# A change to a kernel

A Trainium2 kernel in Tile. Each change is traced through the code before it is run; then its result is given, and at the end why.

## The inputs

From the reference program:

~~~python
kernel_name = 'mk_adj_resnorm_d1_adj_256_054488'
def setup_inputs(seed: int = 0):
    np.random.seed(seed)
    _w = jnp.asarray
    def _rec_inputs():
        import jax
        import jax.numpy as jnp
        _gk = jax.random.key(seed)
        x = -7.109e-05 + 0.9999 * jax.random.normal(jax.random.fold_in(_gk, 1), (8, 2048, 256), jnp.float32)
        _a = jax.random.bernoulli(jax.random.fold_in(_gk, 2), 0.00390625, (2048, 2048))
        _a = jnp.logical_or(_a, jnp.swapaxes(_a, -1, -2))
        _a = jnp.logical_or(_a, jnp.eye(2048, dtype=bool))
        adj = _a.astype(jnp.int32)
        return x, adj
    x, adj = _rec_inputs()
    def _L0_gnn_setup():
        import jax, jax.numpy as jnp
        import numpy as np
        EPS = 1e-05
        def _layernorm(x, g, b):
            mu = jnp.mean(x, axis=-1, keepdims=True)
            var = jnp.mean(jnp.square(x - mu), axis=-1, keepdims=True)
            return (x - mu) * jax.lax.rsqrt(var + EPS) * g + b
        key = jax.random.key(seed)
        ks = jax.random.split(key, 8)
        F, N, C, H = (4096, 64, 256, 8)
        x = jax.random.normal(ks[0], (F, N, C), dtype=jnp.float32)
        adj = jax.random.randint(ks[1], (N, N), 0, 2, dtype=jnp.int32)
        adj = jnp.maximum(adj, jnp.eye(N, dtype=jnp.int32))
        s = 1.0 / np.sqrt(C)
        w_qkv = jax.random.normal(ks[2], (C, 3 * C), dtype=jnp.float32) * s
        w1 = jax.random.normal(ks[3], (C, C), dtype=jnp.float32) * s
        b1 = jnp.zeros((C,), dtype=jnp.float32)
        w2 = jax.random.normal(ks[4], (C, C), dtype=jnp.float32) * s
        b2 = jnp.zeros((C,), dtype=jnp.float32)
        ln1_g = jnp.ones((C,), jnp.float32)
        ln1_b = jnp.zeros((C,), jnp.float32)
        ln2_g = jnp.ones((C,), jnp.float32)
        ln2_b = jnp.zeros((C,), jnp.float32)
        return {'x': x, 'adj': adj, 'w_qkv': w_qkv, 'ln1_g': ln1_g, 'ln1_b': ln1_b, 'ln2_g': ln2_g, 'ln2_b': ln2_b, 'w1': w1, 'b1': b1, 'w2': w2, 'b2': b2}
    _L0_gnn_all = _L0_gnn_setup()
    _L0_gnn_in = {k: v for k, v in _L0_gnn_all.items() if k in ('w_qkv', 'ln1_g', 'ln1_b', 'ln2_g', 'ln2_b', 'w1', 'b1', 'w2', 'b2', )}
    del _L0_gnn_all
    return {
        "x": x,
        "adj": adj,
        "L0_gnn_w_qkv": _L0_gnn_in["w_qkv"],
        "L0_gnn_ln1_g": _L0_gnn_in["ln1_g"],
        "L0_gnn_ln1_b": _L0_gnn_in["ln1_b"],
        "L0_gnn_ln2_g": _L0_gnn_in["ln2_g"],
        "L0_gnn_ln2_b": _L0_gnn_in["ln2_b"],
        "L0_gnn_w1": _L0_gnn_in["w1"],
        "L0_gnn_b1": _L0_gnn_in["b1"],
        "L0_gnn_w2": _L0_gnn_in["w2"],
        "L0_gnn_b2": _L0_gnn_in["b2"],
    }
~~~

## The kernel

This version passes the check below. Parts that the changes do not touch are left out, as marked.

~~~python
import math
from collections import deque
from contextlib import ExitStack
import concourse.bass as bass
import concourse.tile as tile
from concourse import mybir
from concourse._compat import with_exitstack
from concourse.masks import make_identity
F32 = mybir.dt.float32
BF16 = mybir.dt.bfloat16
I32 = mybir.dt.int32
I8 = mybir.dt.int8
F8 = mybir.dt.float8e5
AF = mybir.ActivationFunctionType
ALU = mybir.AluOpType
AX = mybir.AxisListType
P = 128
H = 8
D = 32
CH = 512
EPS = 1e-5
SUM_MIN = 1e-25
SUM_MAX = 1e19
BANK, MORE, WAIT, TURNED, ROOM, INPUTS = -1, -2, -3, -4, -5, -10
STEP, UNIT, TURN, KEPT = 2200, 1024, 1400, 2200
MASKED = -57344.0
CODE = -5.0
BIG = 2.0 ** 64
LOWEST = -3.0e38
def stats(nc, small, t, mhalf):
    st = small.tile([P, nc.vector.BN_STATS_DIM], F32, name="st")
    nc.vector.bn_stats(st, t)
    mv = small.tile([P, nc.vector.BN_AGGR_DIM], F32, name="mv")
    nc.vector.bn_aggr(mv, st)
    rs = small.tile([P, 1], F32, name="rs")
    nc.gpsimd.tensor_scalar(rs, mv[:, 1:2], EPS, 1.0, op0=ALU.add, op1=ALU.mult)
    nc.gpsimd.tensor_tensor(rs, rs, mhalf, ALU.pow)
    return mv, rs
def in_columns(nc, out, lhsT, rhs, start, stop):
    for r in range(0, P, D):
        nc.tensor.matmul(out[r:r + D], lhsT[:, r:r + D], rhs, start=start, stop=stop)
def normalize(nc, dst, t, mv, rs):
    nc.vector.tensor_scalar(dst, t, mv[:, 0:1], rs, op0=ALU.subtract, op1=ALU.mult)
@with_exitstack
def fast_path(ctx, tc, cst, x, adj, out, RS):
    nc = tc.nc
    F, N, C = x.shape
    NCK, TPC, MB = N // CH, CH // P, N // P
    LD = 3
    dp = ctx.enter_context(tc.tile_pool(name="dp", bufs=1, space=bass.MemoryType.DRAM))
    mkp = ctx.enter_context(tc.tile_pool(name="mkp", bufs=MB // 2 + 1))
    ld = ctx.enter_context(tc.tile_pool(name="ld", bufs=LD))
    kp = ctx.enter_context(tc.tile_pool(name="kp", bufs=3 * NCK - 1))
    qp = ctx.enter_context(tc.tile_pool(name="qp", bufs=4))
    vp = ctx.enter_context(tc.tile_pool(name="vp", bufs=3 * NCK - 1))
    pp = ctx.enter_context(tc.tile_pool(name="pp", bufs=12))
    work = ctx.enter_context(tc.tile_pool(name="work", bufs=1))
    yp = ctx.enter_context(tc.tile_pool(name="yp", bufs=2))
    op = ctx.enter_context(tc.tile_pool(name="op", bufs=1))
    small = ctx.enter_context(tc.tile_pool(name="small", bufs=4))
    ps_s = [ctx.enter_context(tc.tile_pool(name=f"ps_s{i}", bufs=1, space=bass.MemoryType.PSUM)) for i in range(3)]
    ps_x = [ctx.enter_context(tc.tile_pool(name=f"ps_x{i}", bufs=1, space=bass.MemoryType.PSUM)) for i in range(2)]
    ctx.enter_context(tc.manual_schedule())
    ident, identb, wqkv, w1s, w2s = cst["ident"], cst["identb"], cst["wqkv"], cst["w1s"], cst["w2s"]
    state = {"pair": 0, "side": None, "turn": 0, "turned": False, "holder": None, "tails": 0, "credit": 0}
    def columns(out, lhsT, rhs, start, stop):
        state["credit"] -= 4 * out.shape[-1]
        in_columns(nc, out, lhsT, rhs, start, stop)
    def transposes(ps, src, ident=ident):
        state["credit"] -= TURN
        for j, s in enumerate(src):
            nc.tensor.transpose(ps[:, j * P:(j + 1) * P], s, ident)
    def score_pair():
        i = state["pair"]
        state["pair"] = (i + 1) % 3
        return ps_s[i].tile([P, 2, CH], F32, name=f"s{i}")
    def bank(dt=F32):
        shape = [P, CH] if dt == F32 else [P, 2, CH]
        if state["side"] is not None:
            i = 1 - state["side"]
            return ps_x[i].tile(shape, dt, name=f"x{i}")
        i = state["turn"]
        state["turn"] = (i + 1) % 5
        pool = ps_s[i] if i < 3 else ps_x[i - 3]
        return pool.tile(shape, dt, name=f"s{i}" if i < 3 else f"x{i - 3}")
    live = [None] * LD
    def take(shape, dt):
        live.pop(0)
        live.append(ld.tile(shape, dt, name="in"))
        return live[-1]
    def give(t):
        live[:] = [None if u is t else u for u in live]
    MD = dp.tile([NCK, MB // 2, P, 2 * CH // 4], I32, name="md")
    MK = {}
    def words(mask):
        return mask.rearrange("p b q -> p (b q)").bitcast(I32)
    def mask_piece(t, qc, k):
        MK[t, qc, k] = mkp.tile([P, 2, CH], F8, name="mask")
        return MK[t, qc, k]
    def mask_blocks(qc, mc, cv, to=None):
        for half in range(2):
            yield BANK
# ... lines 103 to 114 left out
    def load_mask(f, qc, k):
        nc.sync.dma_start(words(mask_piece(f, qc, k)), MD[qc, k])
    QT, KT, V, XT = {}, {}, {}, {}
    XD = [dp.tile([NCK, P, 2, CH], F32, name=f"xd{f}") for f in range(F)]
    def queries(f, c, xT):
        for g in range(2):
            yield from channels(QT, qp, "qT", (f, c, g), xT, g * P)
    def turn_rows(xc, xT):
        for a in range(2):
            yield BANK
            ps = bank()
            transposes(ps, [xc[:, j, a * P:(a + 1) * P] for j in range(TPC)])
            nc.scalar.copy(xT[:, a, :], ps)
    def turn(f, c):
        yield INPUTS - 2
        xc, xT = take([P, TPC, C], F32), take([P, 2, CH], F32)
        nc.sync.dma_start(xc, x[f, c * CH:(c + 1) * CH, :].rearrange("(j p) c -> p j c", p=P))
        yield 5
        yield from turn_rows(xc, xT)
        give(xc)
        yield 1
        nc.sync.dma_start(XD[f][c], xT)
        XT[f, c] = xT
        give(xT)
    def channels(store, pool, name, key, xT, k0):
        yield BANK
        ps = bank()
        for a in range(2):
            if a:
                yield MORE
            columns(ps, wqkv[:, a, k0:k0 + P], xT[:, a, :], start=(a == 0), stop=(a == 1))
        store[key] = pool.tile([P, CH], F32, name=name)
        nc.scalar.copy(store[key], ps)
    def reload(f, c):
        while (f, c) not in XT:
            yield 1
        yield INPUTS - 1
        xT = take([P, 2, CH], F32)
        nc.sync.dma_start(xT, XD[f][c])
        yield 5
        return xT
    def project(f, c, g, xT=None):
        if xT is None:
            xT = yield from reload(f, c)
            while len(KT) < (2 * f + g) * NCK + c:
                yield 1
        yield from channels(KT, kp, "kT", (f, c, g), xT, C + g * P)
        yield BANK
        ps = bank()
        for j in range(TPC):
            if j:
                yield MORE
            for a in range(2):
                columns(ps[:, j * P:(j + 1) * P], xT[:, a, j * P:(j + 1) * P],
                        wqkv[:, a, 2 * C + g * P:2 * C + (g + 1) * P], start=(a == 0), stop=(a == 1))
        v = vp.tile([P, TPC, P], F32, name="v")
        nc.scalar.copy(v, ps.rearrange("p (j c) -> p j c", c=P))
        V[f, c, g] = v
        give(xT)
    PT, O, OT, RC, DT = {}, {}, {}, {}, {}
    def scores(item):
        f, qc, g, mb = item
        pt = PT[item] = pp.tile([P, 4, CH], F32, name="p")
        ps2 = [score_pair() for _ in range(2)]
        for half in (1, 0):
            for j in range(2):
                r = D * (2 * half + j)
                nc.tensor.matmul(ps2[half][:, j, :], KT[f, mb // TPC, g][r:r + D, (mb % TPC) * P:(mb % TPC + 1) * P],
                                 QT[f, qc, g][r:r + D, :], start=True, stop=True)
        for half, ps in enumerate(ps2):
            nc.vector.tensor_tensor(pt[:, 2 * half:2 * half + 2, :], ps,
                                    MK[f, qc, mb // 2][:, mb % 2, None, :].to_broadcast([P, 2, CH]), ALU.add)
    def exponentials(item):
        nc.scalar.activation(PT[item], PT[item], AF.Exp, scale=1.0 / math.sqrt(D))
    LAST = MB - 1
    def values(item):
        f, qc, g, mb = item
        grp = (f, qc, g)
        if mb == 0:
            i = state["side"]
            O[grp] = ps_x[i].tile([P, CH], F32, name=f"x{i}")
        for h in range(4):
            r = D * h
            nc.tensor.matmul(O[grp][r:r + D, :], V[f, mb // TPC, g][:, mb % TPC, r:r + D], PT[item][:, h, :],
                             start=(mb == 0), stop=(mb == LAST))
        if mb == LAST:
            OT[grp] = op.tile([P, CH], F32, name=f"oT{g}")
            nc.scalar.copy(OT[grp], O.pop(grp))
    POOLED = (0, 3, 6, 8, 10, 12, 14)
    MOVED = ((1, 4, 7, 11), (2, 5, 9, 13))
    ALONE = 15
    ENDED = MB - 5
    SUM = 4
    def add_up(item):
        f, qc, g, mb = item
        for chain in MOVED:
            if mb in chain[1:] and not ((f, qc, g) == items[-1][:3] and mb >= ENDED):
                nc.gpsimd.dma_start(PT[f, qc, g, chain[0]], PT.pop(item), accum_op=ALU.add)
        if mb in POOLED[1:] and not ((f, qc, g) == items[-1][:3] and mb >= ENDED):
            first = PT[f, qc, g, POOLED[0]]
            nc.gpsimd.tensor_tensor(first, first, PT.pop(item), ALU.add)
    def norm(t, per=1):
        mv = small.tile([P, TPC, nc.vector.BN_AGGR_DIM], F32, name="mv")
        for j in range(TPC):
            st = small.tile([P, nc.vector.BN_STATS_DIM], F32, name="st")
            nc.vector.bn_stats(st, t[:, j, :])
            nc.vector.bn_aggr(mv[:, j, :], st)
            if j % per == per - 1:
                yield 1
        rs = small.tile([P, TPC], F32, name="rs")
        nc.gpsimd.tensor_scalar(rs, mv[:, :, 1], EPS, 1.0, op0=ALU.add, op1=ALU.mult)
        nc.gpsimd.tensor_tensor(rs, rs, cst["mhalf"], ALU.pow)
        nb = small.tile([P, TPC], F32, name="nb")
        nc.gpsimd.tensor_tensor(nb, mv[:, :, 0], rs, ALU.mult)
        nc.gpsimd.tensor_scalar(nb, nb, -1.0, 1.0, op0=ALU.mult, op1=ALU.mult)
        yield 2
        for j in range(TPC):
            nc.scalar.activation(t[:, j, :], t[:, j, :], AF.Identity, bias=nb[:, j:j + 1], scale=rs[:, j:j + 1])
            if j % per == per - 1:
                yield 1
    def rows(v):
        return v[:, None, :].to_broadcast([P, TPC, C])
    def denominator(f, qc, g, ready):
        grp = (f, qc, g)
        blocks = [ALONE, MOVED[0][0], POOLED[0], MOVED[1][0]]
        late = {2: ready - 1, 3: ready}
        if (f, qc, g) == items[-1][:3]:
            blocks = [POOLED[0], 11, 12, MOVED[0][0], 13, 14, MOVED[1][0], 15]
            late = {n: len(items) - k for n, k in ((2, 2), (3, 1), (4, 1), (5, 0), (6, 0), (7, 0))}
        yield BANK
        ps = bank()
        for n, block in enumerate(blocks):
            if n:
                yield MORE
            while state["now"] < late.get(n, 0):
                yield WAIT
            term = PT.pop((f, qc, g, block))
            state["credit"] -= 4 * CH
            for h in range(4):
                r = D * h
                nc.tensor.matmul(ps[r:r + D, :], cst["halves"][:, g, :], term[:, h, :], start=(n == 0), stop=(n == len(blocks) - 1))
        if g == 0:
            DT[f, qc] = op.tile([P, CH], F32, name="dT")
            nc.scalar.copy(DT[f, qc], ps)
            return
        dT = DT.pop((f, qc))
        nc.vector.tensor_tensor(dT, ps, dT, ALU.add)
        yield 1
        yield BANK
        ps = bank()
        transposes(ps, [dT[:, j::TPC] for j in range(TPC)])
        rc = RC[f, qc] = op.tile([P, TPC, H], F32, name="rc")
        den = ps.rearrange("p (j c) -> p j c", c=P)[:, :, ::D // 2]
        nc.vector.reciprocal(rc, den)
        nc.vector.tensor_tensor(RS[:, 0], RS[:, 0], den, ALU.add)
        nc.vector.tensor_tensor(RS[:, 1], RS[:, 1], den, ALU.min)
        begin = items.index((f, qc, g, LAST)) + SUM + 2
        start(begin, outcome(f, qc) if (f, qc) != (F - 1, NCK - 1) else finish(f, qc), begin)
    def outcome(f, qc):
        yield ROOM
        state["tails"] += 1
        xin = x[f, qc * CH:(qc + 1) * CH, :].rearrange("(p j) c -> p j c", p=P)
        y = yp.tile([P, TPC, C], F32, name="y")
        yield from divide(f, qc, y)
        nc.gpsimd.dma_start(y, xin, accum_op=ALU.add)
        begin = items.index((f, qc, 1, LAST)) + SUM + 2
        if (f, qc) == (F - 1, NCK - 2):
            xb = take([P, TPC, C], F32)
            nc.sync.dma_start(xb, xin)
            start(begin + 8, tail(f, qc, y, xin, 2, xb), begin + 11)
        else:
            start(begin + 10, tail(f, qc, y, xin), begin + 26)
    def divide(f, qc, y):
        rc = RC.pop((f, qc))
        for gg in range(2):
            oT = OT.pop((f, qc, gg))
            yield BANK
            ps = bank()
            transposes(ps, [oT[:, j::TPC] for j in range(TPC)])
            nc.vector.tensor_tensor(y[:, :, gg * P:(gg + 1) * P].rearrange("p j (h d) -> p j h d", d=D),
                                    ps.rearrange("p (j h d) -> p j h d", h=4, d=D),
                                    rc[:, :, gg::2, None].to_broadcast([P, TPC, 4, D]), ALU.mult)
    def tail(f, qc, y, xin, per=1, xb=None):
        yield from norm(y, per)
        yield from feed_forward(y)
        if xb is not None:
            nc.gpsimd.tensor_tensor(xb, xb, rows(cst["be2r"]), ALU.add)
        yield 1
        z = y
        yield from norm(z, per)
        nc.gpsimd.tensor_tensor(z, z, rows(cst["g2r"]), ALU.mult)
        yield 1
        nc.gpsimd.tensor_tensor(z, z, rows(cst["be2r"]) if xb is None else xb, ALU.add)
        yield 1
        if xb is None:
            nc.gpsimd.dma_start(z, xin, accum_op=ALU.add)
            yield 7
        yield from norm(z, per)
        nc.sync.dma_start(out[f, qc * CH:(qc + 1) * CH, :].rearrange("(p j) c -> p j c", p=P), z)
        state["tails"] -= 1
    def half_stats(t):
        mv = small.tile([P, 2, nc.vector.BN_AGGR_DIM], F32, name="mv")
        for j in range(2):
            st = small.tile([P, nc.vector.BN_STATS_DIM], F32, name="st")
            nc.vector.bn_stats(st, t[:, j, :])
            nc.vector.bn_aggr(mv[:, j, :], st)
        rs = small.tile([P, 2], F32, name="rs")
        nc.gpsimd.tensor_scalar(rs, mv[:, :, 1], EPS, 1.0, op0=ALU.add, op1=ALU.mult)
        nc.gpsimd.tensor_tensor(rs, rs, cst["mhalf"][:, 0:2], ALU.pow)
        return mv, rs
    def half_norm(t, mv, rs):
        nb = small.tile([P, 2], F32, name="nb")
        nc.vector.scalar_tensor_tensor(nb, mv[:, :, 0], -1.0, rs, op0=ALU.mult, op1=ALU.mult)
        for j in range(2):
            nc.scalar.activation(t[:, j, :], t[:, j, :], AF.Identity, bias=nb[:, j:j + 1], scale=rs[:, j:j + 1])
    def half_rows(h, y, xr, xb, yT, hT, dst):
        own = slice(2 * h, 2 * h + 2)
        q = slice(2 * h * P, 2 * (h + 1) * P)
        y, xr, xb = y[:, own], xr[:, own], xb[:, own]
        def row2(v):
            return v[:, None, :].to_broadcast([P, 2, C])
        nc.vector.tensor_tensor(y, y, xr, ALU.add)
        if h:
            yield
        found = half_stats(y)
        yield
        half_norm(y, *found)
        nc.gpsimd.tensor_tensor(xr, y, row2(cst["g1r"]), ALU.mult)
        nc.gpsimd.tensor_tensor(xr, xr, row2(cst["be1b2r"]), ALU.add)
        yield
        ps = bank()
        transposes(ps, [y[:, j, a * P:(a + 1) * P] for a in range(2) for j in range(2)])
        for a in range(2):
            nc.scalar.activation(yT[:, a, q], ps[:, a * 2 * P:(a + 1) * 2 * P], AF.Identity,
                                 bias=cst["be1c"][:, a:a + 1], scale=cst["g1c"][:, a:a + 1])
        yield
        ps = bank()
        for d in range(2):
            for a in range(2):
                columns(ps[:, d * 2 * P:(d + 1) * 2 * P], w1s[:, a, d * P:(d + 1) * P], yT[:, a, q], start=(a == 0), stop=(a == 1))
            nc.scalar.activation(hT[:, d, q], ps[:, d * 2 * P:(d + 1) * 2 * P], AF.Relu, bias=cst["b1s"][:, d:d + 1], scale=1.0)
        yield
        ps = bank()
        for j in range(2):
            for d in range(2):
                columns(ps[:, j * C:(j + 1) * C], hT[:, d, (2 * h + j) * P:(2 * h + j + 1) * P], w2s[:, d, :],
                        start=(d == 0), stop=(d == 1))
        z = y
        nc.vector.tensor_tensor(z, ps.rearrange("p (b c) -> p b c", c=C), xr, ALU.add)
        found = half_stats(z)
        yield
        half_norm(z, *found)
        yield
        nc.vector.tensor_tensor(z, z, row2(cst["g2r"]), ALU.mult)
        nc.vector.tensor_tensor(z, z, xb, ALU.add)
        found = half_stats(z)
        yield
        half_norm(z, *found)
        nc.sync.dma_start(dst[:, own], z)
    def finish(f, qc):
        y = yp.tile([P, TPC, C], F32, name="y")
        xr, xb = state["rows"]
        yield from divide(f, qc, y)
        yT, hT = (work.tile([P, 2, CH], F32, name=n) for n in ("turned", "hT"))
        dst = out[f, qc * CH:(qc + 1) * CH, :].rearrange("(p j) c -> p j c", p=P)
        both = [half_rows(h, y, xr, xb, yT, hT, dst) for h in range(2)]
        while both:
            for e in list(both):
                if next(e, both) is both:
                    both.remove(e)
            yield 1
    def feed_forward(y):
        yield TURNED
        state["turned"] = True
        yT = work.tile([P, 2, CH], F32, name="turned")
        for a in range(2):
            yield BANK
            ps = bank()
            transposes(ps, [y[:, j, a * P:(a + 1) * P] for j in range(TPC)])
            nc.scalar.activation(yT[:, a, :], ps, AF.Identity, bias=cst["be1c"][:, a:a + 1], scale=cst["g1c"][:, a:a + 1])
        yield 1
        nc.gpsimd.tensor_tensor(y, y, rows(cst["g1r"]), ALU.mult)
        yield 1
        nc.gpsimd.tensor_tensor(y, y, rows(cst["be1b2r"]), ALU.add)
        hT = work.tile([P, 2, CH], F32, name="hT")
        for d in range(2):
            yield BANK
            ps = bank()
            for a in range(2):
                if a:
                    yield MORE
                columns(ps, w1s[:, a, d * P:(d + 1) * P], yT[:, a, :], start=(a == 0), stop=(a == 1))
            nc.scalar.activation(hT[:, d, :], ps, AF.Relu, bias=cst["b1s"][:, d:d + 1], scale=1.0)
        state["turned"] = False
        yield 1
        z = y
        for jj in range(0, TPC, 2):
            yield BANK
            ps = bank()
            for j in range(jj, jj + 2):
                if j > jj:
                    yield MORE
                for d in range(2):
                    columns(ps[:, (j - jj) * C:(j - jj + 1) * C], hT[:, d, j * P:(j + 1) * P], w2s[:, d, :],
                            start=(d == 0), stop=(d == 1))
            nc.vector.tensor_tensor(z[:, jj:jj + 2, :], ps.rearrange("p (b c) -> p b c", c=C), z[:, jj:jj + 2, :], ALU.add)
    fill = []
    def start(t, gen, due):
        fill.append([t, gen, 1, due])
        fill.sort(key=lambda e: e[3])
    def resume(e, t):
        e[2] = next(e[1], None)
        state["holder"] = e if e[2] in (MORE, WAIT) else None if state["holder"] is e else state["holder"]
        if e[2] is None:
            fill.remove(e)
        elif e[2] > 0:
            e[0] = t + e[2]
    def advance(t, finish=False):
        state["credit"] = min(max(state["credit"], 0) + STEP, KEPT)
        state["now"] = t
        free = not state["holder"]
        def more():
            if state["holder"] and state["holder"][2] == WAIT:
                return False
            due = [e[3] for e in fill if e[2] == BANK and e[0] <= t or e is state["holder"]]
            return finish or state["credit"] >= UNIT or min(due) <= t
        if state["holder"]:
            resume(state["holder"], t)
            while state["holder"] and more():
                resume(state["holder"], t)
        inputs = True
        for e in list(fill):
            while e[2] is not None and e[0] <= t and e is not state["holder"]:
                if e[2] == BANK:
                    if not free or not more():
                        break
                    free = False
                elif e[2] < INPUTS:
                    inputs = inputs and not any(u is not None for u in live[:INPUTS - e[2]])
                    if not inputs:
                        break
                elif e[2] == TURNED and state["turned"] or e[2] == ROOM and state["tails"] == 2:
                    break
                resume(e, t)
            while e is state["holder"] and more():
                resume(e, t)
    items = [(f, qc, g, mb) for f in range(F) for qc in range(NCK) for g in range(2) for mb in range(MB)]
    LEAD = 2
    FRAME = 2 * NCK * MB
    def ask(f, c):
        xT = yield from reload(f, c)
        yield from queries(f, c, xT)
        give(xT)
    NEXT = {1: [(turn, 0)], 2: [(ask, 1)], 20: [(turn, 1)], 34: [(ask, 2)], 40: [(project, 0, 0)], 50: [(turn, 2)],
            60: [(project, 1, 0)], 66: [(ask, 3)], 72: [(turn, 3)], 80: [(project, 2, 0)], 98: [(ask, 0)], 100: [(project, 3, 0)],
            104: [(project, 0, 1)], 108: [(project, 1, 1)], 112: [(project, 2, 1)], 116: [(project, 3, 1)]}
    def begin():
        todo = deque((qc, c) for qc in range(NCK) for c in range(NCK))
        rows, cols = [], deque()
        def fetch():
            if todo:
                qc, c = todo.popleft()
                t = pp.tile([P, 4, CH], F32, name="p").bitcast(I32)
                nc.sync.dma_start(t, adj[qc * CH:(qc + 1) * CH, c * CH:(c + 1) * CH].rearrange("(j p) m -> p j m", p=P))
                cols.append((qc, c, t))
        for c in range(NCK):
            rows.append(pp.tile([P, 4, CH], F32, name="p"))
            xc = rows[c][:, 0:2, :].rearrange("p a (b c) -> p (a b) c", c=C)
            nc.sync.dma_start(xc, x[0, c * CH:(c + 1) * CH, :].rearrange("(j p) c -> p j c", p=P))
            fetch()
        fetch()
        while cols:
            qc, c, col = cols.popleft()
            if c % 2 == 0:
                two = pp.tile([P, 4, CH], F32, name="p").rearrange("p a q -> p (a q)").bitcast(BF16)
            cv = two[:, c % 2 * TPC * CH:(c % 2 + 1) * TPC * CH].rearrange("p (j m) -> p j m", m=CH)
            for half, what in enumerate((CODE, MASKED)):
                part = slice(half * 2 * P, (half + 1) * 2 * P)
                nc.vector.tensor_scalar(cv[:, :, part], col[:, :, part], 0.0, what, op0=ALU.is_le, op1=ALU.mult)
            fetch()
            xT = rows[c][:, 2:4, :]
            if qc == 0:
                yield from turn_rows(rows[c][:, 0:2, :].rearrange("p a (b c) -> p (a b) c", c=C), xT)
                nc.sync.dma_start(XD[0][c], xT)
                XT[0, c] = xT
                if c == 0:
                    yield from queries(0, 0, xT)
                yield from project(0, c, 0, xT)
            elif qc == 1:
                yield from project(0, c, 1, xT)
            if qc and c % 2 == 0:
                out4 = take([P, 4, 2, CH], F8)
                give(out4)
            yield from mask_blocks(qc, c, cv, [out4[:, c % 2 * 2 + i] for i in range(2)] if qc else None)
            if (qc, c) == (1, NCK - 1):
                for k in range(LEAD):
                    scores(items[k])
                exponentials(items[0])
    for _ in begin():
        pass
    state["side"] = 0
    for t, (f, qc, g, mb) in enumerate(items):
        if g == 1 and mb % 2 and (f + 1 < F or qc + 1 < NCK):
            load_mask(f + (qc + 1) // NCK, (qc + 1) % NCK, mb // 2)
        for what, *which in NEXT.get(t % FRAME, []):
            to = f if what is ask and which[0] else f + 1
            if to < F:
                at = (0, 0, 0) if what is turn else (which[0], 0, 0) if what is ask else (0, which[1], which[0] * TPC)
                start(t, what(to, *which), t + 3 * MB if what is turn else items.index((to, *at)) - LEAD - 1)
        if t == len(items) - MB // 2:
            xr, xb = state["rows"] = [take([P, TPC, C], F32) for _ in range(2)]
            nc.sync.dma_start(xr, x[f, qc * CH:(qc + 1) * CH, :].rearrange("(p j) c -> p j c", p=P))
        if t == len(items) - 2:
            nc.gpsimd.tensor_tensor(xb, xr, rows(cst["be2r"]), ALU.add)
        if t:
            advance(t)
        if t + 1 < len(items):
            exponentials(items[t + 1])
        if t + LEAD < len(items):
            nf, _, ng, nmb = items[t + LEAD]
            t0 = t
            while (nf, nmb // TPC, ng) not in V:
                advance(t0, finish=True)
                t0 += 1
            scores(items[t + LEAD])
        values(items[t])
        add_up(items[t])
        if mb == LAST and t + 1 < len(items):
            start(t + 2, denominator(f, qc, g, t + SUM), t + SUM + 4)
        if t == len(items) - 3:
            start(t, denominator(f, qc, g, t), t)
    t = len(items)
    state["side"] = None
    while fill:
        t += 1
        advance(t, finish=True)
@with_exitstack
def general_path(ctx, tc, cst, x, adj, out):
    nc = tc.nc
    F, N, C = x.shape
    NT, NCK, TPC = N // P, N // CH, CH // P
    keep = ctx.enter_context(tc.tile_pool(name="gkeep", bufs=1))
    wk = ctx.enter_context(tc.tile_pool(name="gwork", bufs=1))
    small = ctx.enter_context(tc.tile_pool(name="gsmall", bufs=2))
    psp = ctx.enter_context(tc.tile_pool(name="gps", bufs=2, space=bass.MemoryType.PSUM))
    ident = cst["ident"]
    wqkv, w1s, w2s = cst["wqkv"], cst["w1s"], cst["w2s"]
    qsel = keep.tile([P, 2], F32, name="qsel")
    for i in range(4):
        for par in range(2):
            nc.gpsimd.memset(qsel[i * D:(i + 1) * D, par:par + 1], 1.0 / math.sqrt(D) / BIG if i % 2 == par else 0.0)
    KT = keep.tile([P, 2, N], F32, name="gk")
    QT = keep.tile([P, 2, N], F32, name="gq")
    V = keep.tile([P, NT, C], F32, name="gv")
    with tc.For_i(0, F, 1) as f:
        for c in range(NCK):
            xc = wk.tile([P, TPC, C], F32, name="gx")
            nc.sync.dma_start(xc, x[bass.ds(f, 1), c * CH:(c + 1) * CH, :].rearrange("o (j p) c -> p (o j) c", p=P))
            xT = wk.tile([P, 2, CH], F32, name="gxT")
            ps = psp.tile([P, 2, CH], F32, name="g")
            for a in range(2):
                for j in range(TPC):
                    nc.tensor.transpose(ps[:, a, j * P:(j + 1) * P], xc[:, j, a * P:(a + 1) * P], ident)
            nc.scalar.copy(xT, ps)
            for dst, k0 in ((KT, C), (QT, 0)):
                ps = psp.tile([P, 2, CH], F32, name="g")
                for g in range(2):
                    for a in range(2):
                        nc.tensor.matmul(ps[:, g, :], wqkv[:, a, k0 + g * P:k0 + (g + 1) * P], xT[:, a, :],
                                         start=(a == 0), stop=(a == 1))
                nc.scalar.copy(dst[:, :, c * CH:(c + 1) * CH], ps)
            ps = psp.tile([P, 2, CH], F32, name="g")
            psv = ps.rearrange("p a (b c) -> p (a b) c", c=C)
            for j in range(TPC):
                for a in range(2):
                    nc.tensor.matmul(psv[:, j, :], xT[:, a, j * P:(j + 1) * P], wqkv[:, a, 2 * C:],
                                     start=(a == 0), stop=(a == 1))
            nc.scalar.copy(V[:, c * TPC:(c + 1) * TPC, :], psv)
        with tc.For_i(0, N, P) as n0:
            xs = wk.tile([P, C], F32, name="gxs")
            nc.sync.dma_start(xs, x[bass.ds(f, 1), bass.ds(n0, P), :].rearrange("o p c -> p (o c)"))
            ai = wk.tile([P, N], I32, name="gai")
            nc.sync.dma_start(ai, adj[bass.ds(n0, P), :])
            adjs = wk.tile([P, N], F32, name="gadj")
            nc.vector.tensor_scalar(adjs, ai, 0.0, -1.0, op0=ALU.is_le, op1=ALU.mult)
            q = wk.tile([P, 2, P], F32, name="gqn")
            nc.vector.tensor_copy(q, QT[:, :, bass.ds(n0, P)])
            qz = wk.tile([P, 2, 2, P], F32, name="gqz")
            for par in range(2):
                nc.vector.tensor_scalar(qz[:, :, par, :], q, qsel[:, par:par + 1], None, op0=ALU.mult)
            y = wk.tile([P, C], F32, name="gy")
            for h in range(H):
                g, i = divmod(h, 4)
                j, par = divmod(i, 2)
                sm = wk.tile([P, N], F32, name="gsm")
                mx = small.tile([P, NCK], F32, name="gmx")
                for mc in range(NCK):
                    ps = psp.tile([P, CH], F32, name="g")
# ... lines 613 to 617 left out
                nb = small.tile([P, 1], F32, name="gnb")
                nc.vector.tensor_reduce(nb, mx, AX.X, ALU.max, negate=True)
                sums = small.tile([P, 1], F32, name="gsum")
                nc.scalar.activation(sm, sm, AF.Exp, bias=nb, scale=1.0, accum_out=sums)
                rsum = small.tile([P, 1], F32, name="grs")
                nc.vector.reciprocal(rsum, sums)
                o = psp.tile([P, D], F32, name="go")
                for mc in range(NCK):
                    pt = psp.tile([P, TPC, P], F32, name="g")
                    for r in range(TPC):
                        nc.tensor.transpose(pt[:, r, :], sm[:, mc * CH + r * P:mc * CH + (r + 1) * P], ident)
                    pts = wk.tile([P, TPC, P], F32, name="gpt")
# ... lines 630 to 639 left out
            py = psp.tile([P, 2, P], F32, name="g")
            for a in range(2):
                nc.tensor.transpose(py[:, a, :], y[:, a * P:(a + 1) * P], ident)
            yT = wk.tile([P, 2, P], F32, name="gyT")
            nc.scalar.copy(yT, py)
            ph = psp.tile([P, 2, P], F32, name="g")
# ... lines 646 to 648 left out
            hT = wk.tile([P, 2, P], F32, name="ghT")
            for d in range(2):
                nc.scalar.activation(hT[:, d, :], ph[:, d, :], AF.Relu, bias=cst["b1s"][:, d:d + 1], scale=1.0)
            pf = psp.tile([P, C], F32, name="g")
            for d in range(2):
                nc.tensor.matmul(pf, hT[:, d, :], w2s[:, d, :], start=(d == 0), stop=(d == 1))
            z = wk.tile([P, C], F32, name="gz")
# ... lines 656 to 681 left out
):
    nc = tc.nc
    F, N, C = x.shape
    assert C == H * D == 2 * P and N % CH == 0
    NCK, TPC = N // CH, CH // P
    const = ctx.enter_context(tc.tile_pool(name="const", bufs=1))
    cst = {}
    def weight(name, src):
        t = cst[name] = const.tile([P, 2, src.shape[1]], F32, name=name)
        nc.scalar.dma_start(t, src.rearrange("(a p) k -> p a k", p=P))
    def row_of(pool, name, v):
        t = cst[name] = pool.tile([P, C], F32, name=name)
        nc.gpsimd.dma_start(t, bass.AP(tensor=v.tensor, offset=v.offset, ap=[[0, P], [1, C]]))
    def cols_of(name, v):
        t = cst[name] = const.tile([P, 2], F32, name=name)
        nc.gpsimd.dma_start(t, v.rearrange("(a p) -> p a", p=P))
# ... lines 698 to 705 left out
    with tc.tile_pool(name="tmp", bufs=1) as tmp:
        row_of(tmp, "b2r", b2)
        nc.gpsimd.tensor_tensor(cst["be1b2r"], cst["be1b2r"], cst.pop("b2r"), ALU.add)
    cst["ident"] = const.tile([P, P], F32, name="ident")
    make_identity(nc, cst["ident"])
    cst["identb"] = const.tile([P, P], BF16, name="identb")
    nc.vector.tensor_copy(cst["identb"], cst["ident"])
    cst["ones"] = const.tile([P, D], F32, name="ones")
    nc.gpsimd.memset(cst["ones"], 1.0)
    cst["mhalf"] = const.tile([P, TPC], F32, name="mhalf")
    nc.gpsimd.memset(cst["mhalf"], -0.5)
    cst["halves"] = const.tile([P, 2, D], F32, name="halves")
# ... lines 718 to 720 left out
    RS = const.tile([P, 2, TPC, H], F32, name="RS")
# ... lines 722 to 724 left out
    with tc.tile_pool(name="gd", bufs=1) as gd, \
            tc.tile_pool(name="gdp", bufs=1, space=bass.MemoryType.PSUM) as gdp:
        ok = gd.tile([P, 2], F32, name="ok")
# ... lines 728 to 731 left out
        ps = gdp.tile([2, 1], F32, name="okp")
        nc.tensor.matmul(ps, ok, cst["ones"][:, 0:1], start=True, stop=True)
        n_ok = gd.tile([2, 1], F32, name="nok")
        nc.vector.tensor_copy(n_ok, ps)
        ps1 = gdp.tile([1, 1], F32, name="okq")
        nc.tensor.matmul(ps1, n_ok, cst["ones"][0:2, 0:1], start=True, stop=True)
        bad = gd.tile([1, 1], I32, name="bad")
        nc.vector.tensor_scalar(bad, ps1, 2.0 * P, None, op0=ALU.is_lt)
        flag = nc.values_load(bad[0:1, 0:1], min_val=0, max_val=1)
    with tc.If(flag > 0):
        with tc.tile_pool(name="grow", bufs=1) as grow:
# ... lines 743 to 745 left out
_PRE = "L0_gnn_"
_INS = ["x", "adj"] + [_PRE + n for n in ("w_qkv", "ln1_g", "ln1_b", "ln2_g", "ln2_b", "w1", "b1", "w2", "b2")]
_OUTS = [((8, 2048, 256), "float32")]
def kernel(**inputs):
# ... lines 750 to 756 left out
    for name in _INS:
        a = _np.ascontiguousarray(inputs[name])
        arrays[f"in_{name}_dram"] = a
        args.append(nc.dram_tensor(f"in_{name}_dram", a.shape, _mybir.dt.from_np(a.dtype), kind="ExternalInput").ap())
    for i, (shape, dtype) in enumerate(_OUTS):
        dt = _mybir.dt.from_np(_np.dtype(dtype))
        args.append(nc.dram_tensor(f"out_{i}_dram", shape, dt, kind="ExternalOutput").ap())
# ... lines 764 to 768 left out
~~~

## The check

Each version is built for the chip and then run in the instruction-level simulator with its race detector on. The run must end, and the outputs must be finite and agree with the reference within bounds. A version can fail by a data race, a semaphore race, a deadlock, NaN or inf, wrong values, a read of memory that it has not written, or a refusal by the build. The simulator fills memory that was never written with NaN and refuses most reads of bytes that still belong to an earlier tile. Tile gives a tile its slot at its first write; tiles of one tag take their slots in the order in which the code first writes them, while other ready work may be reordered; a deadlock over slots is found when the kernel is built.

## Change 1, to the kernel above

~~~diff
--- before.py
+++ after.py
@@ -171,11 +171,29 @@
         nc.scalar.copy(v, ps.rearrange("p (j c) -> p j c", c=P))
         V[f, c, g] = v
         give(xT)
+    ENDING = (F - 1, NCK - 1, 1)
+    HQ = CH // 2
+    def parted(pt):
+        return pt.rearrange("p a (b q) -> p (a b) q", b=2).rearrange("p (b i) q -> p b i q", b=2)
     PT, O, OT, RC, DT = {}, {}, {}, {}, {}
     def scores(item):
         f, qc, g, mb = item
         pt = PT[item] = pp.tile([P, 4, CH], F32, name="p")
         ps2 = [score_pair() for _ in range(2)]
+        if item[:3] == ENDING:
+            h, k = divmod(mb, MB // 2)
+            views = [ps.rearrange("p a (b q) -> p (a b) q", b=2) for ps in ps2]
+            for first in (0, 1):
+                for b in (1, 0):
+                    for a in range(2):
+                        i = 2 * a + (first + b) % 2
+                        r, m = D * i, 2 * k + b
+                        nc.tensor.matmul(views[b][:, i, :], KT[f, m // TPC, g][r:r + D, (m % TPC) * P:(m % TPC + 1) * P],
+                                         QT[f, qc, g][r:r + D, h * HQ:(h + 1) * HQ], start=True, stop=True)
+            for b in range(2):
+                nc.vector.tensor_tensor(parted(pt)[:, b], views[b],
+                                        MK[f, qc, k][:, b, None, h * HQ:(h + 1) * HQ].to_broadcast([P, 4, HQ]), ALU.add)
+            return
         for half in (1, 0):
             for j in range(2):
                 r = D * (2 * half + j)
@@ -190,6 +208,21 @@
     def values(item):
         f, qc, g, mb = item
         grp = (f, qc, g)
+        if grp == ENDING:
+            h, k = divmod(mb, MB // 2)
+            if k == 0:
+                O[grp] = ps_x[state["side"]].tile([P, CH], F32, name=f"x{state['side']}")
+            for b in range(2):
+                m = 2 * k + b
+                for i in range(4):
+                    r = D * i
+                    nc.tensor.matmul(O[grp][r:r + D, 0:HQ], V[f, m // TPC, g][:, m % TPC, r:r + D], parted(PT[item])[:, b, i, :],
+                                     start=(m == 0), stop=(m == LAST))
+            if k == MB // 2 - 1:
+                if h == 0:
+                    OT[grp] = op.tile([P, CH], F32, name=f"oT{g}")
+                nc.scalar.copy(OT[grp][:, h * HQ:(h + 1) * HQ], O.pop(grp)[:, 0:HQ])
+            return
         if mb == 0:
             i = state["side"]
             O[grp] = ps_x[i].tile([P, CH], F32, name=f"x{i}")
@@ -203,16 +236,24 @@
     POOLED = (0, 3, 6, 8, 10, 12, 14)
     MOVED = ((1, 4, 7, 11), (2, 5, 9, 13))
     ALONE = 15
-    ENDED = MB - 5
     SUM = 4
     def add_up(item):
         f, qc, g, mb = item
+        if item[:3] == ENDING:
+            h = mb // (MB // 2) * (MB // 2)
+            if mb - h in (2, 4):
+                first = PT[f, qc, g, h]
+                nc.gpsimd.tensor_tensor(first, first, PT.pop(item), ALU.add)
+            elif mb - h == 3:
+                nc.gpsimd.dma_start(PT[f, qc, g, h + 1], PT.pop(item), accum_op=ALU.add)
+            return
         for chain in MOVED:
-            if mb in chain[1:] and not ((f, qc, g) == items[-1][:3] and mb >= ENDED):
+            if mb in chain[1:]:
                 nc.gpsimd.dma_start(PT[f, qc, g, chain[0]], PT.pop(item), accum_op=ALU.add)
-        if mb in POOLED[1:] and not ((f, qc, g) == items[-1][:3] and mb >= ENDED):
+        if mb in POOLED[1:]:
             first = PT[f, qc, g, POOLED[0]]
             nc.gpsimd.tensor_tensor(first, first, PT.pop(item), ALU.add)
+    CALM = (15, 0, 1)
     def norm(t, per=1):
         mv = small.tile([P, TPC, nc.vector.BN_AGGR_DIM], F32, name="mv")
         for j in range(TPC):
@@ -238,9 +279,6 @@
         grp = (f, qc, g)
         blocks = [ALONE, MOVED[0][0], POOLED[0], MOVED[1][0]]
         late = {2: ready - 1, 3: ready}
-        if (f, qc, g) == items[-1][:3]:
-            blocks = [POOLED[0], 11, 12, MOVED[0][0], 13, 14, MOVED[1][0], 15]
-            late = {n: len(items) - k for n, k in ((2, 2), (3, 1), (4, 1), (5, 0), (6, 0), (7, 0))}
         yield BANK
         ps = bank()
         for n, block in enumerate(blocks):
@@ -269,19 +307,25 @@
         nc.vector.tensor_tensor(RS[:, 0], RS[:, 0], den, ALU.add)
         nc.vector.tensor_tensor(RS[:, 1], RS[:, 1], den, ALU.min)
         begin = items.index((f, qc, g, LAST)) + SUM + 2
-        start(begin, outcome(f, qc) if (f, qc) != (F - 1, NCK - 1) else finish(f, qc), begin)
+        start(begin, outcome(f, qc), begin)
     def outcome(f, qc):
         yield ROOM
         state["tails"] += 1
         xin = x[f, qc * CH:(qc + 1) * CH, :].rearrange("(p j) c -> p j c", p=P)
         y = yp.tile([P, TPC, C], F32, name="y")
-        yield from divide(f, qc, y)
-        nc.gpsimd.dma_start(y, xin, accum_op=ALU.add)
         begin = items.index((f, qc, 1, LAST)) + SUM + 2
         if (f, qc) == (F - 1, NCK - 2):
             xb = take([P, TPC, C], F32)
             nc.sync.dma_start(xb, xin)
-            start(begin + 8, tail(f, qc, y, xin, 2, xb), begin + 11)
+            yield from divide(f, qc, y)
+            yield 1
+            nc.vector.tensor_tensor(y, y, xb, ALU.add)
+            start(begin + 3, tail(f, qc, y, xin, 2, xb), begin + 18)
+            return
+        yield from divide(f, qc, y)
+        nc.gpsimd.dma_start(y, xin, accum_op=ALU.add)
+        if f == F - 1:
+            start(begin + 7, tail(f, qc, y, xin, 2), begin + 18)
         else:
             start(begin + 10, tail(f, qc, y, xin), begin + 26)
     def divide(f, qc, y):
@@ -301,7 +345,9 @@
             nc.gpsimd.tensor_tensor(xb, xb, rows(cst["be2r"]), ALU.add)
         yield 1
         z = y
-        yield from norm(z, per)
+        yield from norm(z, per if per == 1 else TPC)
+        while xb is None and f == F - 1 and state["now"] % MB not in CALM:
+            yield 1
         nc.gpsimd.tensor_tensor(z, z, rows(cst["g2r"]), ALU.mult)
         yield 1
         nc.gpsimd.tensor_tensor(z, z, rows(cst["be2r"]) if xb is None else xb, ALU.add)
@@ -327,62 +373,99 @@
         nc.vector.scalar_tensor_tensor(nb, mv[:, :, 0], -1.0, rs, op0=ALU.mult, op1=ALU.mult)
         for j in range(2):
             nc.scalar.activation(t[:, j, :], t[:, j, :], AF.Identity, bias=nb[:, j:j + 1], scale=rs[:, j:j + 1])
-    def half_rows(h, y, xr, xb, yT, hT, dst):
-        own = slice(2 * h, 2 * h + 2)
-        q = slice(2 * h * P, 2 * (h + 1) * P)
-        y, xr, xb = y[:, own], xr[:, own], xb[:, own]
+    def closing(h):
+        f, qc, g = ENDING
+        own, part, t0 = slice(2 * h, 2 * h + 2), slice(h * HQ, (h + 1) * HQ), len(items) - MB // 2 * (2 - h)
+        terms = [(5, 6), (1, 7), (0, 7), (6, 8), (7, 8)]
+        dst = out[f, qc * CH + h * HQ:qc * CH + (h + 1) * HQ, :].rearrange("(p j) c -> p j c", p=P)
         def row2(v):
             return v[:, None, :].to_broadcast([P, 2, C])
+        yield BANK
+        ps = bank()
+        for n, (block, when) in enumerate(terms):
+            if n:
+                yield MORE
+            while state["now"] < t0 + when:
+                yield WAIT
+            term = parted(PT.pop((*ENDING, block + h * MB // 2)))
+            state["credit"] -= 4 * CH
+            for b in range(2):
+                for i in range(4):
+                    r = D * i
+                    nc.tensor.matmul(ps[r:r + D, 0:HQ], cst["halves"][:, g, :], term[:, b, i, :],
+                                     start=(n + b == 0), stop=(n + b == len(terms)))
+        dT = DT[f, qc]
+        nc.vector.tensor_tensor(dT[:, part], ps[:, 0:HQ], dT[:, part], ALU.add)
+        if h == 0:
+            state["y"] = yp.tile([P, TPC, C], F32, name="y")
+            state["ff"] = [work.tile([P, 2, CH], F32, name=n) for n in ("turned", "hT")]
+        y, (yT, hT) = state["y"][:, own], state["ff"]
+        xr, xb = (t[:, own] for t in state["rows"])
+        def turned_sums():
+            ps = bank()
+            transposes(ps, [dT[:, part][:, j::2] for j in range(2)])
+            den = ps[:, 0:HQ].rearrange("p (j c) -> p j c", c=P)[:, :, ::D // 2]
+            rc = op.tile([P, 2, H], F32, name="rc")
+            nc.vector.reciprocal(rc, den)
+            return rc, den
+        def count(den):
+            nc.vector.tensor_tensor(RS[:, 0, own], RS[:, 0, own], den, ALU.add)
+            nc.vector.tensor_tensor(RS[:, 1, own], RS[:, 1, own], den, ALU.min)
+        yield 1
+        if h == 0:
+            yield BANK
+            rc, den = turned_sums()
+            count(den)
+        yield BANK
+        po = bank()
+        transposes(po, [OT[f, qc, gg][:, part][:, j::2] for gg in range(2) for j in range(2)])
+        if h:
+            rc, den = turned_sums()
+        for gg in range(2):
+            nc.vector.tensor_tensor(y[:, :, gg * P:(gg + 1) * P].rearrange("p j (h d) -> p j h d", d=D),
+                                    po[:, gg * HQ:(gg + 1) * HQ].rearrange("p (j h d) -> p j h d", h=4, d=D),
+                                    rc[:, :, gg::2, None].to_broadcast([P, 2, 4, D]), ALU.mult)
         nc.vector.tensor_tensor(y, y, xr, ALU.add)
+        found = half_stats(y)
         if h:
-            yield
-        found = half_stats(y)
-        yield
+            count(den)
+        yield 1
         half_norm(y, *found)
         nc.gpsimd.tensor_tensor(xr, y, row2(cst["g1r"]), ALU.mult)
         nc.gpsimd.tensor_tensor(xr, xr, row2(cst["be1b2r"]), ALU.add)
-        yield
+        yield BANK
         ps = bank()
         transposes(ps, [y[:, j, a * P:(a + 1) * P] for a in range(2) for j in range(2)])
         for a in range(2):
-            nc.scalar.activation(yT[:, a, q], ps[:, a * 2 * P:(a + 1) * 2 * P], AF.Identity,
+            nc.scalar.activation(yT[:, a, part], ps[:, a * HQ:(a + 1) * HQ], AF.Identity,
                                  bias=cst["be1c"][:, a:a + 1], scale=cst["g1c"][:, a:a + 1])
-        yield
-        ps = bank()
+        yield 1
         for d in range(2):
+            yield BANK
+            ps = bank()
             for a in range(2):
-                columns(ps[:, d * 2 * P:(d + 1) * 2 * P], w1s[:, a, d * P:(d + 1) * P], yT[:, a, q], start=(a == 0), stop=(a == 1))
-            nc.scalar.activation(hT[:, d, q], ps[:, d * 2 * P:(d + 1) * 2 * P], AF.Relu, bias=cst["b1s"][:, d:d + 1], scale=1.0)
-        yield
+                columns(ps[:, 0:HQ], w1s[:, a, d * P:(d + 1) * P], yT[:, a, part], start=(a == 0), stop=(a == 1))
+            nc.scalar.activation(hT[:, d, part], ps[:, 0:HQ], AF.Relu, bias=cst["b1s"][:, d:d + 1], scale=1.0)
+        yield 1
+        yield BANK
         ps = bank()
         for j in range(2):
+            if j:
+                yield MORE
             for d in range(2):
-                columns(ps[:, j * C:(j + 1) * C], hT[:, d, (2 * h + j) * P:(2 * h + j + 1) * P], w2s[:, d, :],
-                        start=(d == 0), stop=(d == 1))
+                columns(ps[:, j * C:(j + 1) * C], hT[:, d, part][:, j * P:(j + 1) * P], w2s[:, d, :], start=(d == 0), stop=(d == 1))
         z = y
         nc.vector.tensor_tensor(z, ps.rearrange("p (b c) -> p b c", c=C), xr, ALU.add)
         found = half_stats(z)
-        yield
+        yield 1
         half_norm(z, *found)
-        yield
+        yield 1
         nc.vector.tensor_tensor(z, z, row2(cst["g2r"]), ALU.mult)
         nc.vector.tensor_tensor(z, z, xb, ALU.add)
         found = half_stats(z)
-        yield
+        yield 1
         half_norm(z, *found)
-        nc.sync.dma_start(dst[:, own], z)
-    def finish(f, qc):
-        y = yp.tile([P, TPC, C], F32, name="y")
-        xr, xb = state["rows"]
-        yield from divide(f, qc, y)
-        yT, hT = (work.tile([P, 2, CH], F32, name=n) for n in ("turned", "hT"))
-        dst = out[f, qc * CH:(qc + 1) * CH, :].rearrange("(p j) c -> p j c", p=P)
-        both = [half_rows(h, y, xr, xb, yT, hT, dst) for h in range(2)]
-        while both:
-            for e in list(both):
-                if next(e, both) is both:
-                    both.remove(e)
-            yield 1
+        nc.sync.dma_start(dst, z)
     def feed_forward(y):
         yield TURNED
         state["turned"] = True
@@ -521,10 +604,11 @@
             if to < F:
                 at = (0, 0, 0) if what is turn else (which[0], 0, 0) if what is ask else (0, which[1], which[0] * TPC)
                 start(t, what(to, *which), t + 3 * MB if what is turn else items.index((to, *at)) - LEAD - 1)
-        if t == len(items) - MB // 2:
+        if t == len(items) - MB:
             xr, xb = state["rows"] = [take([P, TPC, C], F32) for _ in range(2)]
-            nc.sync.dma_start(xr, x[f, qc * CH:(qc + 1) * CH, :].rearrange("(p j) c -> p j c", p=P))
-        if t == len(items) - 2:
+            nc.sync.dma_start(xr.rearrange("p (h j) c -> p h j c", h=2),
+                              x[f, qc * CH:(qc + 1) * CH, :].rearrange("(h p j) c -> p h j c", h=2, p=P))
+        if t == len(items) - MB + 6:
             nc.gpsimd.tensor_tensor(xb, xr, rows(cst["be2r"]), ALU.add)
         if t:
             advance(t)
@@ -541,8 +625,9 @@
         add_up(items[t])
         if mb == LAST and t + 1 < len(items):
             start(t + 2, denominator(f, qc, g, t + SUM), t + SUM + 4)
-        if t == len(items) - 3:
-            start(t, denominator(f, qc, g, t), t)
+        for h in range(2):
+            if t == len(items) - MB // 2 * (2 - h) + 4:
+                start(t + 1, closing(h), len(items) + h)
     t = len(items)
     state["side"] = None
     while fill:
~~~

### Trace

1. Hunks. Sizes: N=2048, NCK=4, TPC=4, MB=16, HQ=256, len(items)=8·4·2·16=1024, ENDING=(7,3,1) covers t=1008..1023.
- `scores`: for ENDING, two key blocks by half the queries into `ps2` (two banks each), then into `parted(pt)`.
- `values`: for ENDING, accumulates into columns 0:256 of a new `O[grp]` tile per half (tag x0), copied to halves of `oT1`.
- `add_up`: new sums for ENDING; `ENDED` removed; `CALM` added.
- `denominator`: last-group case removed; always starts `outcome`.
- `outcome`: (7,2) loads `xb` first and adds on VectorE; new start times.
- `tail`: `norm` granularity, wait on `CALM`.
- `half_rows` and `finish` replaced by `closing(h)`: tags x1, rc, y, turned, hT, `RS`, `DT`, `OT`.
- Main loop: `xr`, `xb` taken at t=1008 with a new layout; `closing` started at t=1012 and 1020.

2. `scores`. `views[b]` is [P,4,256]; heads 0,1 lie in the first bank, heads 2,3 in the second. Order of (b,i): first=0 gives (1,1),(1,3),(0,0),(0,2); first=1 gives (1,0),(1,2),(0,1),(0,3). All eight pairs are written once. Do two row tiles share a bank? (1,1), rows 32:64, and (1,0), rows 0:32, both write the first bank of `views[1]`, four matmuls apart. The Trainium skill, PSUM — Partial Sum Buffer, states that writes from different row tiles into one bank must be synchronised by software and collide otherwise. It also states that matmuls start and finish in program order, which orders ends but does not exclude overlap. In the earlier code each matmul owned its bank. The four matmuls of one `first` round use four row groups and four banks. (1,0) uses row group 0, last used by (0,0), and (0,1) uses group 1, used by (1,1). (1,0) shares its row group with (0,0), issued after (1,1), so the order looks built to separate them by row-group occupancy. No semaphore shown does so. This stays a possible bank conflict.

3. Mask and keys. At mb=0: h=0,k=0, m=0,1, `MK[7,3,0][:, b]`. At mb=15: h=1,k=7, m=14,15, `KT[7,3,1]`. `MK[f,qc,k][:, b]` holds block 2k+b, matching the old `mb // 2`, `mb % 2`. No later mask load occurs at (7,3), since `f + 1 < F or qc + 1 < NCK` is false, so all eight pieces stay. The guard on `V` tests `nmb // TPC`, while `m // TPC` runs ahead; all g=1 projections of frame 7 were started in frame 6, so the keys exist. `start=True` on each quarter clears bits only, and nothing accumulates. `mask_blocks` is partly left out.

4. `values`. m runs 0..15 per half; `start=(m == 0)`, `stop=(m == LAST)` both occur. Each head has its own quadrant. At mb=7 `OT[grp]` is created and columns 0:256 copied; at mb=8 a new x0 tile follows after that copy; mb=15 fills 256:512. Tag oT1 has one slot, held by `OT[7,2,1]` until `divide(7,2)`. That begins at index 991+6=997, ahead of 1015 unless `ROOM` stalls it.

5. `add_up`. Per half, offsets 2 and 4 add into 0, offset 3 into 1. Left are 0,1,5,6,7, exactly `terms`. `block + h * MB // 2` evaluates as (h·16)//2 = 8h. Each pop follows its producer: h=0, t0=1008, block 5 is item 1013, read at now≥1014; block 7 is item 1015, read at now≥1016. For h=1, t0=1016, `when`=8 needs 1024; the final loop starts at t=1025. Both blocks b of a term sum into the same queries, which is right since they are different key blocks.

6. The accumulation flags in `closing`. `start=(n + b == 0)` is true only at n=0,b=0, for each quadrant i. `stop=(n + b == len(terms))` needs n+b=5, with n≤4 and b≤1, so only n=4,b=1, the last matmul per quadrant. Correct.

7. Banks. While `state["side"]` is 0, `bank()` returns x1, guarded by `BANK` and the holder. `closing(0)` holds x1 from 1018 to 1022. `denominator(7,3,0)` is started at t=1007 for 1009, ready 1011, due 1015, sorted ahead of `closing(0)` (due 1024); it creates `DT[7,3]` before `closing` reads it. With a holder, `free` is false, so no other generator takes a bank. At h=0, `count(den)` is traced before the next `yield BANK`, so `den` is read before `po` takes its bank. At h=1 two banks are live, `po` and `turned_sums()`. This is reached after now≥1025, when side is None and five pools rotate, so they differ. The late `count(den)` occurs before any yield, so no rotation intervenes.

8. Does `closing(1)` take its bank at the right time? It starts at 1021, but `closing(0)`, sorted ahead of it, takes the banks until well into the final loop, so it takes its bank when side is None and five pools rotate; by then now≥1025 meets every `when`.

9. Layouts. `dT[:, part][:, j::2]` puts query h·256+2p+j on partition p. `xr` is loaded as "(h p j)", giving row h·256+2p+j at slot 2h+j, and `dst` uses "(p j)" within the half. `po` order is gg then j, so `po[:, gg*HQ:...]` is (j,h,d). `den` has stride 16 over 128 columns, 8 values, and `gg::2` picks four. Each VectorE op has one PSUM input. The feed-forward column order j·128+p matches between `yT`, `hT` and `z`. `dT[:, part]` was written in full by the g=0 copy.

10. `ld` slots (3, tag "in"). `outcome(7,2)` takes `xb` at about 997, never given; at 1008 `xr` and the second `xb` are taken. That makes three live tiles in three slots. Frame 7 still runs `ask` at 896+66=962 and is done. `take` order against first write: old `xb` (997), `xr` (1008), new `xb` (1014), consistent. In `tail`, `xb += be2r` comes after `y += xb`, so the residual is added unmodified.

11. Tags turned, hT, y. `closing(0)` writes `state["ff"]` without `yield TURNED`. Is `tail(7,2)` past its feed-forward by then? It starts near 1000; `norm` with per=2 takes about 6 steps, then feed-forward needs 6 banks, at most one per step, due 1015, competing with `denominator` (1009–1012). Its tiles are created near 1006–1010, before `state["ff"]` at about 1022. It sorts ahead of `closing(0)`, whose first `yT` write needs three more banks. Its hT reads are therefore very probably traced first. `y` has two slots: (7,2) and the closing tile, with (7,1) finished before the closing tile is created. Tag rc: `RC[7,2]` was consumed near 999.

12. `pp` pressure (12 slots). At about 1011 the live tiles are up to four terms of (7,3,0), offsets 0,1,3 and two ahead, nine in all. Near 1016 there are five of h=0 shrinking, plus three. This fits.

13. Weighing. Indices, flags, layouts and slots close. The riskiest new access is the pair of row-tile writes into one score bank in step 2; the loop order `i = 2 * a + (first + b) % 2` places three other matmuls between them, one on the later write's own row group. The timing of step 11 is a smaller risk. Neither is certain, so the forecast is a pass, with a bank conflict as the main alternative.

Verdict before the run: it passes the check (chance of passing: 62 in 100).

### Result

The version failed with a data race.

~~~text
PsumBankConflict: PSUM bank conflict (core 0): PE WRITE(s1_26707) and the earlier PE WRITE(s1_26707) both use PSUM bank 2, partitions 0-31, and nothing orders them: the earlier instruction is PE instruction #14941 and engine PE is only synchronized with PE instructions through #14936. PSUM collision: two Tensor Engine matmuls from different row tiles (stationary operands at SBUF partitions 32 and 0, tiling mode 32x128) write the same PSUM bank quadrant (partitions 0-127 and 0-127) without ordering. The PE array runs different row tiles of one tiling mode concurrently; on trn2 this is NRT error 1004 (PSUM_COLLISION) at 4 or more fp32 columns per matmul and silently wrong sums at 1-2 columns.
Prior Instruction I-26708 :  PE Matmult wait:S[DVE_49]>=3039 out=[dt.float32@s1_26707_set+256:[[1024, 128], [1, 256]]] in=[dt.float32@qT_25923_set+16384:[[512, 32], [1, 256]], dt.float32@kT_23908_set+16512:[[512, 32], [1, 128]]] start_tensor_calc=True stop_tensor_calc=True tile_size=(32, 128) tile_position=(32, 0) 
Current Instruction I-26712 :  PE Matmult out=[dt.float32@s1_26707_set:[[1024, 128], [1, 256]]] in=[dt.float32@qT_25923_set:[[512, 32], [1, 256]], dt.float32@kT_23908_set+128:[[512, 32], [1, 128]]] start_tensor_calc=True stop_tensor_calc=True tile_size=(32, 128) tile_position=(0, 0) 
~~~

## Trying a fix

Step 2 found this: stationary partitions 32 and 0 are its pairs (1,1), at `+256`, and (1,0) in one bank of `views[1]`, here bank 2 of `s1_26707`. A repair must give each head its own bank; every bank of `views` holds two.

~~~diff
--- before.py
+++ after.py
@@ -175,5 +175,5 @@
     HQ = CH // 2
     def parted(pt):
-        return pt.rearrange("p a (b q) -> p (a b) q", b=2).rearrange("p (b i) q -> p b i q", b=2)
+        return pt.rearrange("p i (b q) -> p b i q", b=2)
     PT, O, OT, RC, DT = {}, {}, {}, {}, {}
     def scores(item):
@@ -183,15 +183,14 @@
         if item[:3] == ENDING:
             h, k = divmod(mb, MB // 2)
-            views = [ps.rearrange("p a (b q) -> p (a b) q", b=2) for ps in ps2]
-            for first in (0, 1):
-                for b in (1, 0):
-                    for a in range(2):
-                        i = 2 * a + (first + b) % 2
-                        r, m = D * i, 2 * k + b
-                        nc.tensor.matmul(views[b][:, i, :], KT[f, m // TPC, g][r:r + D, (m % TPC) * P:(m % TPC + 1) * P],
-                                         QT[f, qc, g][r:r + D, h * HQ:(h + 1) * HQ], start=True, stop=True)
             for b in range(2):
-                nc.vector.tensor_tensor(parted(pt)[:, b], views[b],
-                                        MK[f, qc, k][:, b, None, h * HQ:(h + 1) * HQ].to_broadcast([P, 4, HQ]), ALU.add)
+                for i in (2, 3, 0, 1):
+                    r, m = D * i, 2 * k + b
+                    nc.tensor.matmul(ps2[i // 2][:, i % 2, b * HQ:(b + 1) * HQ],
+                                     KT[f, m // TPC, g][r:r + D, (m % TPC) * P:(m % TPC + 1) * P],
+                                     QT[f, qc, g][r:r + D, h * HQ:(h + 1) * HQ], start=True, stop=True)
+            for a, ps in enumerate(ps2):
+                nc.vector.tensor_tensor(pt[:, 2 * a:2 * a + 2, :].rearrange("p i (b q) -> p i b q", b=2),
+                                        ps.rearrange("p i (b q) -> p i b q", b=2),
+                                        MK[f, qc, k][:, None, :, h * HQ:(h + 1) * HQ].to_broadcast([P, 2, 2, HQ]), ALU.add)
             return
         for half in (1, 0):
~~~

Each of the four score banks now receives one head, hence one row tile, with key blocks b=0 and b=1 in its two halves. The new `parted` returns the same (b, i, q) indices over the head-major tile, so `values` and `closing` read the right terms. Counts of tiles and instructions stay the same. The remaining risks are the permuted view, the mask broadcast over heads, and a later fault in `closing` that the first one hid; a pass is likely. Chance of passing: 80 in 100.

The patched version passed the check.

The run confirms that the bank conflict is gone and that the permuted view in `parted` and the mask broadcast over heads pass; the patched version was not run on a chip. The patch cures the fault: no wait is added, and the eight matmuls and two mask adds per item remain. It gives up only the add per key block, now one per pair of heads. Its two hunks were tested together, so neither is proven alone. A bank for each head is one repair, not the only one, as "must" suggested: a wait between the two writes to a bank would also meet the rule.

## Why change 1 failed

The rule that decides the case stands in the message and in the Trainium skill, PSUM — Partial Sum Buffer: different row tiles may not write one bank at once, and software must synchronise them. In the kernel before the change `ps2[half][:, j, :]` protected these lines by giving each row tile a whole bank.

On a chip an overlap of these 256-column writes raises error 1004 by that page; whether the three matmuls in between prevent the overlap is not run.

The trace in hindsight. Step 2 found the reported pair, "(1,1), rows 32:64, and (1,0), rows 0:32", and then softened it: "the order looks built to separate them by row-group occupancy". It took sharing row group 0 with (0,0) as a sign that (1,0) is held back until (1,1) has finished. Neither the code nor the rule it cited supports that; step 2 itself wrote "No semaphore shown does so". The eight matmuls are issued in one run and no wait orders the pair. Step 13 called it "The riskiest new access" and still forecast a pass.

One gap in step 2: "(0,1) uses group 1, used by (1,1)" is true of row groups but concerns different banks. The bank partner of (0,1) is (0,0), four matmuls earlier, an unreported pair of the same kind; (1,3) with (1,2) and (0,2) with (0,3) are two more.

The patched version leaves the tags and timing of steps 11 and 12 as they were and passed, so neither brought a fault in the check.

To carry over. When a change packs several matmul outputs into one PSUM bank, list for each bank the SBUF start partitions of the operands of each matmul that writes it, and the output partitions. Writes from two different row tiles of one tiling mode to the same 32-partition quadrant of one bank are a conflict when nothing orders them; spacing them apart in issue order is not synchronisation.
